# Windowed attention, MLP and a spectral long convolution over image tokens

A Trainium2 kernel in Tile, and a series of changes to it. Each change is traced through the code, then its result is given.

For each of four images, `step(k)` pipelines windowed attention: TensorE forms logits and weighted sums, ScalarE takes exponentials, VectorE and GpSimd normalise, and `finish_image` adds the MLP and writes token spectra to `ud0` and `ud`. The convolution then walks 31 chunks of eight frequencies, of which the first three are padding. `make` contracts `mc` with the filter spectra into a `g` tile through PSUM banks of `ps_g`, and `product` multiplies it with the token spectra in `ps_y` and stores the sums in `yd`. The last part loads `yd` into two ring tiles that reuse the `g` slots, applies in-place butterflies on VectorE, and accumulates the inverse transform in eight PSUM banks before adding the residual and storing `out`. Tile derives the waits from tile accesses and slot releases, and `manual_schedule` fixes program order up to `order.close()`.

## The inputs

The reference program's inputs, by name, type and shape:

~~~text
x: float32 [4, 56, 56, 128]
L0_conv_ln1_w: float32 [128]
L0_conv_ln1_b: float32 [128]
L0_conv_w_qkv: float32 [128, 384]
L0_conv_b_qkv: float32 [384]
L0_conv_rpb: float32 [4, 49]
L0_conv_w_proj: float32 [128, 128]
L0_conv_b_proj: float32 [128]
L0_conv_ln2_w: float32 [128]
L0_conv_ln2_b: float32 [128]
L0_conv_w_fc1: float32 [128, 512]
L0_conv_b_fc1: float32 [512]
L0_conv_w_fc2: float32 [512, 128]
L0_conv_b_fc2: float32 [128]
L1_attn_Wq: float32 [128, 128]
L1_attn_bq: float32 [128]
L1_attn_Wk: float32 [128, 128]
L1_attn_bk: float32 [128]
L1_attn_Wv: float32 [128, 128]
L1_attn_bv: float32 [128]
L1_ffn_sigma: float32 [16]
L1_ffn_phi: float32 [4096, 16]
L1_ffn_M_u: float32 [4, 3, 128, 128]
L1_ffn_M_phi_plus: float32 [4, 16, 128, 128]
L1_ffn_M_phi_minus: float32 [4, 16, 128, 128]
L1_ffn_log_weights: float32 [4]
L1_ffn_gumbel: float32 [4]
~~~

## The kernel

This version passes the check below. Parts that the changes do not touch are left out, as marked.

~~~python
import itertools
from contextlib import ExitStack
import concourse.bass as bass
import concourse.tile as tile
from concourse import mybir
from concourse.masks import make_identity
from concourse._compat import with_exitstack
FP = mybir.dt.float32
AF = mybir.ActivationFunctionType
ALU = mybir.AluOpType
AX = mybir.AxisListType
PSUM = bass.MemoryType.PSUM
DRAM = bass.MemoryType.DRAM
B, H, W, C = 4, 56, 56, 128
T = H * W
NH, HD, WIN, PAD = 4, 32, 7, 3
HP, WP = H + 2 * PAD, W + 2 * PAD
HID = 4 * C
TP = 2 * W
NT = T // TP
NG = 7
GR = H // NG
GT = GR * W
XQ = GT // TP
QC = 14
NQ = W // QC
TQ = GR * QC
KR, KC = GR + 2 * PAD, QC + 2 * PAD
KEYS = KR * KC
KAT = (0, 6, 8)
CK = 6 * KC
MK = 2 * KC
MID = 64
NEG = -1.0e30
NK, NSEG, NLAG = 16, 4, 3
NP = 4
N = T // NP
NF = (T + N) // 2
PH = 8
L = N // PH
R = NF // PH
RT = (0, R - C)
SLOTS = (0, 6, 4, 2, 1, 7, 5, 3)
BACK = ((0, 2, 4, 6), (1, 5), (3, 7))
FC = 8
NCH = -(-R // FC)
SKIP = NCH * FC - R
FB = 4
CW = FC * PH * 2
RW = 2 * FC * NCH
ROOT = 0.5**0.5
EPS = 1e-5
@with_exitstack
def conv_attn_hybrid_kernel(ctx: ExitStack, tc: tile.TileContext, a: dict, out: bass.AP):
    nc = tc.nc
    cpool = ctx.enter_context(tc.tile_pool(name="const", bufs=1))
    dram = ctx.enter_context(tc.tile_pool(name="scratch", bufs=1, space=DRAM))
    xd = dram.tile([B, T, C], FP, name="xd")
    ud0 = dram.tile([C, NP * B, CW], FP, name="ud0")
    ud = dram.tile([C, (NCH - 1) * NP * B * CW + 1024], FP, name="ud")
    ud_of = ud[:, : (NCH - 1) * NP * B * CW].rearrange("c (g n w) -> c g n w", g=NCH - 1, w=CW)
    pd = dram.tile([2 * NK, NCH * CW], FP, name="pd")
    yd = dram.tile([2, R, C + 8, C], FP, name="yd")
    front = ExitStack()
    fp = front.enter_context(tc.tile_pool(name="front", bufs=1))
    attention = ExitStack()
    ap = attention.enter_context(tc.tile_pool(name="attention", bufs=1, side="right"))
    ps_s = front.enter_context(tc.tile_pool(name="ps_s", bufs=4, space=PSUM))
    ps_m = front.enter_context(tc.tile_pool(name="ps_m", bufs=3, space=PSUM))
    ps_a = front.enter_context(tc.tile_pool(name="ps_a", bufs=1, space=PSUM))
    order = ExitStack()
    order.enter_context(tc.manual_schedule())
    def bank(name):
        return ps_s.tile([C, 512], FP, tag="s", name=name)
    def load(pool, name, shape, src, queue=None, tag=None, bufs=1):
        t = pool.tile(shape, FP, tag=tag or name, name=name, bufs=bufs)
        (queue or nc.scalar).dma_start(t, src)
        return t
    def column(pool, name):
        return load(pool, name + "_col", [C, 1], a[name].unsqueeze(1))
    places = [fp.tile([C, NG, GT], FP, name=f"x{i}") for i in range(2)]
    xs = [places[b % 2] for b in range(B)]
    def fetch(b, groups=range(NG)):
        for g in groups:
            nc.sync.dma_start(xs[b][:, g], a["x"][b, :, g])
# ... lines 86 to 95 left out
    eps = cpool.tile([C, 1], FP, name="eps")
    nc.gpsimd.memset(eps, EPS)
    ident = cpool.tile([C, C], FP, name="ident")
    make_identity(nc, ident)
    kt = ap.tile([C, HP, WP], FP, name="kt")
    strips = ap.tile([C, NQ, HP + 1, KC], FP, name="strips")
    heads = [ap.tile([TQ, NH, MID], FP, name=f"heads{i}") for i in range(2)]
    twice = [ap.tile([C, NQ, 2, MID], FP, name=f"twice{i}") for i in range(2)]
    middle = [ap.tile([C, C], FP, name=f"middle{i}") for i in range(4)]
# ... lines 105 to 108 left out
    w_qkv = ap.tile([C, 3 * C], FP, name="w_qkv")
    b_qkv = ap.tile([C, 2], FP, name="b_qkv")
    vbias = ap.tile([CK, 3, 3, C], FP, name="vbias")
    mbias = ap.tile([C, 3, C], FP, name="mbias")
    def fold(dst, w0, n, ln_w, name):
        if ln_w is not None:
            nc.vector.tensor_scalar(w0, w0, ln_w, None, ALU.mult)
        ps = bank(f"fold_{name}")
        nc.tensor.matmul(ps[:, :n], center, w0, start=True, stop=True)
        nc.vector.tensor_copy(dst, ps[:, :n])
    def shifted(dst, w0, n, ln_b, b0, name):
        ps = bank(f"shift_{name}")
        for i in range(n):
            nc.tensor.matmul(
                ps[:, i : i + 1], w0[:, i * C : (i + 1) * C], ln_b, start=True, stop=True
            )
        nc.vector.tensor_add(dst, ps[:, :n], b0)
# ... lines 126 to 153 left out
    w_fc1 = fp.tile([C, HID], FP, name="w_fc1")
    b_fc1 = fp.tile([C, 4], FP, name="b_fc1")
    w_l = fp.tile([C, 3, C], FP, name="w_l")
    gate = cpool.tile([C, 2, 4], FP, name="gate")
    weights = cpool.tile([C, 4], FP, name="weights")
    mask = cpool.tile([C, NSEG], FP, name="mask")
    on = cpool.tile([C, NP], FP, name="on")
    mus = fp.tile([C, NSEG, NLAG, C], FP, name="mus")
    late = {}
    def setup_loads():
# ... lines 164 to 173 left out
        wl0 = fp.tile([C, 3, C], FP, tag="xf", name="wl0", bufs=2)
# ... lines 175 to 182 left out
        both = fp.tile([C, 2 * C * NP + 6 * C], FP, tag="ln", name="filters_in")
# ... lines 184 to 189 left out
    def setup_dense():
        shifted(b_fc1, late["fc10"], 4, late["ln2_b"], late["bfc10"], "fc1")
        fold(w_fc1, late["fc10"], HID, late["ln2_w"], "fc1")
        fold(
            w_l.rearrange("c i e -> c (i e)"),
            late["wl0"].rearrange("c i e -> c (i e)"),
            3 * C,
            None,
            "l",
        )
    def setup_gates():
        def small(n, name):
            return fp.tile([C, n], FP, name=name)
# ... lines 203 to 241 left out
        for i in range(4):
            mu = fp.tile([C, NLAG, C], FP, tag="t", name=f"mu{i}", bufs=3)
# ... lines 244 to 250 left out
    def segment(token):
        return 0 if token < T // 8 else 1 if token < T // 4 else 2 if token < T // 2 else 3
    PHASES = (0, 4, 1, 5, 2, 6, 3, 7)
    def waves(order=PHASES, pool=fp, bufs=5):
        todo = [(j, p) for j in range(NP) for p in order]
        ready = []
        for n in range(len(todo) + bufs - 1):
            if n < len(todo):
                t = pool.tile([L, RW], FP, tag="tab", name=f"tab{n}", bufs=bufs)
                nc.sync.dma_start(t, a["tab"][todo[n]])
                ready.append(t)
            if n >= bufs - 1:
                yield ready.pop(0)
    def evens(eng, e, y, out):
        def all_of(v):
            last = " ".join("nf"[: len(v.shape) - 3])
            return v.rearrange(f"c p r {last} -> c (p r) {last}")
        eng.tensor_tensor(all_of(e[:, :2]), all_of(y[:, :2]), all_of(y[:, 2:]), ALU.add)
        eng.tensor_tensor(e[:, 2], y[:, 0], y[:, 2], ALU.subtract)
        eng.tensor_tensor(e[:, 3, 0], y[:, 3, 1], y[:, 1, 1], ALU.subtract)
        eng.tensor_tensor(e[:, 3, 1], y[:, 1, 0], y[:, 3, 0], ALU.subtract)
        if len(e.shape) > 4:
            e = e.rearrange("c p r n f -> c p r (n f)")
        eng.tensor_tensor(out[:, :2], e[:, ::2], e[:, 1::2], ALU.add)
        eng.tensor_tensor(out[:, 2:], e[:, ::2], e[:, 1::2], ALU.subtract)
    def odds(eng, o, y):
        t, sd, q = o[:, 0], o[:, 1], o[:, 2]
        eng.tensor_tensor(t[:, 0, 0], y[:, 0, 0], y[:, 2, 1], ALU.add)
        eng.tensor_tensor(t[:, 0, 1], y[:, 0, 1], y[:, 2, 0], ALU.subtract)
        eng.tensor_tensor(t[:, 1, 0], y[:, 0, 0], y[:, 2, 1], ALU.subtract)
        eng.tensor_tensor(t[:, 1, 1], y[:, 0, 1], y[:, 2, 0], ALU.add)
        eng.tensor_tensor(sd[:, 0], y[:, 1], y[:, 3], ALU.add)
        eng.tensor_tensor(sd[:, 1], y[:, 1], y[:, 3], ALU.subtract)
        eng.tensor_tensor(q[:, 0, 0], sd[:, 1, 0], sd[:, 0, 1], ALU.add)
        eng.tensor_tensor(q[:, 0, 1], sd[:, 1, 1], sd[:, 0, 0], ALU.subtract)
        eng.tensor_tensor(q[:, 1, 0], sd[:, 1, 0], sd[:, 0, 1], ALU.subtract)
        eng.tensor_tensor(q[:, 1, 1], sd[:, 1, 1], sd[:, 0, 0], ALU.add)
    def filters():
        tab = itertools.chain([late["wave"]], late["waves"])
        sums = fp.tile([C, RW], FP, tag="tw", name="fsums", bufs=3)
# ... lines 291 to 307 left out
        phi = fp.tile([2 * NK, NCH, PH, 2, FC], FP, tag="ab", name="phi")
# ... lines 309 to 327 left out
    BATCHES = ((0, 1, 2, 3), (4, 5, 6))
    def temp(name):
        return fp.tile([C, GT], FP, tag="t", name=name, bufs=3)
    def stats(view, n, rs, keep=None):
        for r, batch in enumerate(BATCHES):
            sqs = []
            for g in batch:
                xm = bank(f"xm_{n}_{g}")
                nc.tensor.matmul(xm[:, :GT], center, view(g), start=True, stop=True)
                sq = fp.tile([C, GT], FP, tag="sq", name=f"sq_{n}_{g}", bufs=4)
# ... lines 338 to 368 left out
    def busy(n):
        for _ in range(n if spare else 0):
            nc.tensor.matmul(
                spare[-1][:, GT:], ident, ident[:, : 512 - GT], start=True, stop=True,
                skip_group_check=True,
            )
# ... lines 375 to 391 left out
    def rsqrt_tile(n):
        return fp.tile([C, GT], FP, tag="rsa" if n[0] == "a" else "rs", name=f"rs_{n}")
    def tiles(flat):
        return flat.rearrange("c (t h w) -> c t h w", t=NQ, h=GR)
    rs1 = {}
    def start_image(b):
        rs1[b] = rsqrt_tile(f"a{b}")
        yield from stats(lambda g: xs[b][:, g], f"a{b}", rs1[b])
    def keys(b, r):
        def emit(g, rb):
            here = slice(PAD + GR * g, PAD + GR * g + GR)
            inner = strips[:, :, here, PAD : PAD + QC]
            nc.vector.tensor_tensor(inner, tiles(rb), tiles(xs[b][:, g]), ALU.mult)
            nc.gpsimd.tensor_copy(
                strips[:, 1:, here, :PAD], strips[:, : NQ - 1, here, QC : QC + PAD]
            )
            nc.gpsimd.tensor_copy(
                strips[:, : NQ - 1, here, PAD + QC :], strips[:, 1:, here, PAD : 2 * PAD]
            )
# ... lines 411 to 426 left out
    def queries(b, g):
# ... lines 428 to 432 left out
        qts[b, g] = ap.tile([C, GT], FP, tag="qt", name=f"qt_{b}_{g}", bufs=2)
# ... lines 434 to 440 left out
    def normed(b, n):
        return fp.tile([C, NLAG - 1 + T], FP, tag="ln", name=f"ln_{n}{b}")
    def finish_image(b, own=None):
        x = xs[b]
        def roots(n):
            if own is None:
                return rsqrt_tile(f"{n}{b}")
            return [
                own.tile([C, GT], FP, tag=f"rs{r}", name=f"rs_{n}{b}_{r}") for r in range(2)
            ]
# ... lines 451 to 453 left out
        hts = {}
        def into(ln, off=0):
            def emit(g, rb):
                at = off + g * GT
                nc.vector.tensor_tensor(ln[:, at : at + GT], rb, x[:, g], ALU.mult)
            return emit
        def mlp(g):
            if g:
                po = bank(f"pf_{b}_{g - 1}")
            for i in range(4):
# ... lines 464 to 471 left out
                if g < NG:
# ... lines 473 to 480 left out
                    ht = fp.tile([C, GT], FP, tag="h", name=f"h_{b}_{g}_{i}", bufs=5)
# ... lines 482 to 500 left out
        part = fp.tile([C, NG], FP, tag="part", name=f"part_{b}")
# ... lines 502 to 517 left out
        kv = fp.tile([C, 2], FP, tag="kv", name=f"kv_{b}")
# ... lines 519 to 529 left out
        def raster(flat):
            return flat.rearrange("c (t h w) -> c h t w", t=NQ, h=GR)
# ... lines 532 to 543 left out
        def scale(g, rb):
            u = ut[:, off + g * GT : off + (g + 1) * GT]
            nc.vector.tensor_tensor(u, rb, u, ALU.mult)
# ... lines 547 to 570 left out
        def residual(g):
            pf = ps_s.tile([TP, XQ, C], FP, tag="s", name=f"pf_{b}_{g}")
            for t in range(XQ):
                nc.tensor.transpose(pf[:, t, :], xr[g][:, t::XQ], ident)
            if own:
                xf = cp.tile([TP, XQ, C], FP, tag=f"ys{g % 2}", name=f"xf_{b}_{g}")
            else:
                xf = fp.tile([TP, XQ, C], FP, tag="xf", name=f"xf_{b}_{g}", bufs=2)
# ... lines 579 to 584 left out
        def last_steps(groups):
            for g in groups:
                recent(g)
                yield 2.3
                if g:
                    residual(g - 1)
                    yield 0.5
        ab = fp.tile([C, NCH, PH, 2 * FC], FP, tag="ab", name=f"ab_{b}")
        abs_of = (own.tile([C, NCH, PH, 2 * FC], FP, name="ab2") if own else ab, ab)
        for j in range(NP):
            before, ab = abs_of[(j + 1) % 2], abs_of[j % 2]
            toks = []
            for half in range(2):
                ps = ps_s.tile([L, 4, C], FP, tag="s", name=f"pt_{b}_{j}_{half}")
# ... lines 599 to 608 left out
                toks.append(fp.tile([L, 4, C], FP, tag="tok", name=f"tok_{b}_{j}_{half}", bufs=3))
                nc.scalar.copy(toks[half], ps)
                yield 0.4
            for i, p in enumerate(PHASES):
# ... lines 613 to 617 left out
                if p >= 4 and not (own and p == 6):
                    w = fp.tile([C, NCH, 2 * FC], FP, tag="tw", name=f"w_{b}_{j}_{p}", bufs=3)
                    nc.scalar.copy(w, src)
                    nc.gpsimd.tensor_tensor(s, s, w, ALU.add)
                    if p % 2:
                        w = fp.tile([C, NCH, 2 * FC], FP, tag="tw", name=f"wr_{b}_{j}_{p}", bufs=3)
# ... lines 624 to 637 left out
            nc.sync.dma_start(ud0[:, B * j + b], spectrum[:, 0])
            nc.sync.dma_start(ud_of[:, :, B * j + b], spectrum[:, 1:])
            if b < B - 1:
                yield from last_steps(range(2 * j, min(2 * j + 2, NG)))
# ... lines 642 to 646 left out
    STEPS = B * NG * NQ
    inflight = {}
    def place(k):
        b, rest = divmod(k, NG * NQ)
        g, t = divmod(rest, NQ)
        return b, g, t
    def logits(k):
        b, g, t = place(k)
        r0, c0 = GR * g, QC * t
        p = ap.tile([TQ, NH, KEYS], FP, tag="p", name=f"p_{k}", bufs=3)
        low = ap.tile([TQ, NH], FP, tag="low", name=f"low_{k}", bufs=3)
        den = ap.tile([TQ, NH], FP, tag="den", name=f"den_{k}", bufs=3)
        pls = [bank(f"pl_{k}_{h}") for h in range(NH)]
        for h in range(NH):
            hs = slice(HD * h, HD * h + HD)
            nc.tensor.matmul(
                pls[h][:TQ, :KEYS],
                qts[b, g][hs, t * TQ : (t + 1) * TQ],
# ... lines 665 to 682 left out
    def exps(k):
        f = inflight[k]
        for h in range(NH):
            nc.scalar.activation(
                f["p"][:, h, :],
                f["p"][:, h, :],
                AF.Exp,
                bias=f["low"][:, h : h + 1],
                scale=-1.0,
                accum_out=f["den"][:, h : h + 1],
            )
    def shares(k):
        f = inflight[k]
        nc.vector.reciprocal(f["den"], f["den"])
        for h in range(NH):
            nc.gpsimd.tensor_scalar(
                f["p"][:, h, :], f["p"][:, h, :], f["den"][:, h : h + 1], 1.0, ALU.mult, ALU.mult
            )
        nc.gpsimd.tensor_copy(heads[k % 2][:, :, :MK], f["p"][:, :, CK : CK + MK])
    def turn(k):
        f = inflight[k]
        f["ppt"], f["pt"] = [], []
        for c in range(3):
            rows_of, n = (C, NH // 2) if c == 1 else (CK, NH)
            ppt = ps_m.tile([rows_of, n, TQ], FP, tag="m", name=f"ppt_{k}_{c}")
            for i in range(n):
                if c == 1:
                    of = heads[k % 2][:, 2 * i : 2 * i + 2].rearrange("q h k -> q (h k)")
                else:
                    of = f["p"][:, i, KC * KAT[c] : KC * KAT[c] + CK]
                nc.tensor.transpose(ppt[:, i, :], of, ident[:TQ, :TQ])
            f["ppt"].append(ppt)
            f["pt"].append(
                ap.tile([rows_of, n, TQ], FP, tag=f"pt{c}", name=f"pt_{k}_{c}", bufs=2)
            )
    def turned(k, c, copy):
        copy(inflight[k]["pt"][c], inflight[k]["ppt"][c])
    shared = {}
    def values(k):
# ... lines 722 to 724 left out
        pv = ps_m.tile([C, 4, C], FP, tag="m", name=f"pv_{k}")
        outer = (2,) if g else (0, 2)
        for c in (1, *outer):
            at = r0 + KAT[c]
            nc.tensor.matmul(
                pv[: C if c == 1 else CK, c, :],
                twice[(NG * b + g) % 2][:, t] if c == 1 else strips[:, t, at : at + 6],
                w_qkv[:, 2 * C :],
                start=True,
                stop=True,
            )
        n = len(outer)
        v = ap.tile([CK, n, C], FP, tag=f"v{n}", name=f"v_{k}", bufs=7 if g else 4)
        i = 2 if g == NG - 1 else 1
# ... lines 739 to 743 left out
        def of(x, i):
            here = slice(MID * i, MID * i + MK)
            return x[here].rearrange("k (a b d) -> k b a d", a=2, b=2)[:, i]
        for i in range(2):
            nc.vector.tensor_tensor(of(m, i), of(pv[:, 1], i), of(mbias[:, j], i), ALU.add)
# ... lines 749 to 751 left out
    def sums(k):
        b, g, t = place(k)
        f = inflight.pop(k)
        if t == 0:
            pavs[b, g] = ps_a.tile([C, 512], FP, tag="av", name=f"pav_{b}_{g}")
            spare.append(pavs[b, g])
        for c in range(3):
            for h in range(NH):
                hs = slice(HD * h, HD * h + HD)
                nc.tensor.matmul(
                    pavs[b, g][hs, t * TQ : (t + 1) * TQ],
                    f["v"][c][:, hs],
# ... lines 764 to 767 left out
                )
    added = set()
    def gathered(b, g):
        att = ap.tile([C, GT], FP, tag="att", name=f"att_{b}_{g}")
        nc.scalar.copy(att, pavs.pop((b, g))[:, :GT])
        return att
    def projected(b, g, att):
        po = bank(f"po_{b}_{g}")
        nc.tensor.matmul(po[:, :GT], late["w_proj"], att, start=True, stop=True)
        x = xs[b]
        nc.vector.scalar_tensor_tensor(
            x[:, g], po[:, :GT], late["b_proj"], x[:, g], ALU.add, ALU.add
        )
        added.add((b, g))
    def step(k):
        end = None
        if k >= 2 and (k - 2) % NQ == NQ - 1:
            end = place(k - 2)[:2]
        if 0 <= k + 1 < STEPS:
            shares(k + 1)
        if end:
            att = gathered(*end)
        if 0 <= k < STEPS:
            turn(k)
            turned(k, 0, nc.scalar.copy)
            turned(k, 1, nc.scalar.copy)
            turned(k, 2, nc.vector.tensor_copy)
        if k + 2 < STEPS:
            logits(k + 2)
            lows(k + 2)
            exps(k + 2)
        if 0 <= k - 1 < STEPS:
            sums(k - 1)
        if 0 <= k + 1 < STEPS:
            values(k + 1)
        if end:
            projected(*end, att)
    def run(units):
        for _ in units:
            pass
# ... lines 808 to 814 left out
    PER = NG * NQ
    for b in range(B):
# ... lines 817 to 838 left out
        for n in range(PER):
            step(PER * b + n)
            due = cost * (n + 1) / (PER - 3)
            while units is not None and spent <= due:
                if held is None:
                    held = next(units, "end")
                if held == "end":
                    units = None
                elif held == "image":
                    if (b - 1, NG - 1) not in added:
                        break
                    held = None
                elif held == "step":
                    held = None
                    break
                elif held == "keys":
                    if n < 19:
                        break
                    held = None
                else:
                    spent += held
                    held = None
            if n == PER - 3 and units is not None:
                run(u for u in units)
                units = None
            ahead = PER * b + n + 3
            if ahead < STEPS and ahead % NQ == 0:
                queries(*place(ahead)[:2])
    for k in (STEPS, STEPS + 1):
        step(k)
    attention.close()
    mpool = ctx.enter_context(tc.tile_pool(name="matrices", bufs=1, side="right"))
    mc = mpool.tile([C, C // 4, C], FP, name="mc")
    def matrices(wp):
        wide = C // 4 * C // 4
        flat = mc.rearrange("c e d -> c (e d)")
        for sl in range(4):
            cols = slice(sl * wide, (sl + 1) * wide)
            for i in range(4):
                for s, name in enumerate(("M_phi_plus", "M_phi_minus")):
                    t = wp.tile([C, wide], FP, tag="mat", name=f"mat_{sl}_{i}_{s}", bufs=6)
                    nc.sync.dma_start(t, a[name][i][:, cols])
                    if i == 0 and s == 0:
                        nc.vector.tensor_scalar(
                            flat[:, cols], t, gate[:, 0, 0:1], None, ALU.mult
                        )
                    else:
                        nc.vector.scalar_tensor_tensor(
# ... lines 887 to 889 left out
                            flat[:, cols],
                            ALU.mult,
                            ALU.add,
                        )
                    yield
    filters_in, fetched, made, spectra, sums = {}, {}, {}, {}, {}
    def fetch_tokens(c):
        n = NP * B
        x = cp.tile([C, n, CW], FP, tag="xc", name=f"xc{c}")
        src = ud_of[:, c - 1] if c else ud0
        for part in (slice(n),) if c else (slice(n - B), slice(n - B, n)):
            nc.sync.dma_start(x[:, part], src[:, part])
        fetched[c] = x
    def tokens(c):
        if c:
            fetch_tokens(c)
        n, x = NP * B, fetched.pop(c)
        y = x.rearrange("c n (p r f) -> c p r n f", r=2, f=FC)
        gp = nc.gpsimd
        of, tag, bufs = [C, 3, 2, 2, n, FC], *(("od", 1) if c else ("v", 2))
        if c == 0:
            od = cp.tile(of, FP, tag=tag, name=f"od{c}", bufs=bufs)
        v = cp.tile([C, 3, n * FC, PH], FP, tag="v", name=f"v{c}")
        w = v[:, 1:].rearrange("c r k m -> c m r k")
        ev = cp.tile([C, 4, 2, n, FC], FP, tag="od", name=f"ev{c}", bufs=1)
        evens(gp if c else nc.vector, ev, y[:, :4], w[:, :4])
        if c:
            od = cp.tile(of, FP, tag=tag, name=f"od{c}", bufs=bufs)
        odds(gp, od, y[:, 4:])
        od = od.rearrange("c i p r n f -> c i p r (n f)")
        gp.tensor_tensor(w[:, 4:6], od[:, 0], od[:, 2], ALU.add)
        gp.tensor_tensor(w[:, 6:], od[:, 0], od[:, 2], ALU.subtract)
        gp.tensor_scalar(v[:, 0], v[:, 2], -1.0, 1.0, ALU.mult, ALU.mult)
        spectra[c] = v
    def filters_of(k):
        t = cp.tile([C, FB * CW], FP, tag="ph", name=f"ph{k}")
        n = min(FB, NCH - FB * k) * CW
        for rg in range(4):
            (nc.scalar if k else nc.sync).dma_start(
                t[32 * rg : 32 * rg + 32, :n], pd[:, FB * CW * k : FB * CW * k + n]
            )
        filters_in[k] = t
    def make(c, u):
        if u == 0:
            made[c] = gpools[c % 2].tile([C, CW, C], FP, tag="g", name=f"g{c}")
        g, t, at = made[c], filters_in[c // FB], c % FB * CW
        banks = [ps_g.tile([C, 4, CW], FP, tag="g", name=f"pg_{c}_{u}_{i}") for i in range(4)]
        for q in range(4):
            for rg in range(4):
                r = slice(32 * rg, 32 * rg + 32)
                nc.tensor.matmul(
                    banks[rg][:, q, :],
                    mc[r, 4 * u + q, :],
                    t[r, at : at + CW],
                    start=True,
                    stop=True,
                )
        for rg in range(4):
            into = g[:, :, 32 * rg + 4 * u : 32 * rg + 4 * u + 4]
            src = banks[rg].rearrange("c q n -> c n q")
            if c == 0:
                into, src = (
                    z.rearrange("c (x f) q -> c x f q", f=FC)[:, :, SKIP:] for z in (into, src)
                )
            if rg % 2:
                nc.scalar.copy(into, src)
            else:
                nc.vector.tensor_copy(into, src)
    def weights(v, r, f, m):
        return v[:, r : r + 2].rearrange("c r (n f) m -> c f m (r n)", f=FC)[:, f, m]
    def product(c, part):
        v, g = spectra[c], made[c]
        f0 = part // 4 * 4
        h, skip = part // 2 % 2, max(SKIP - f0, 0) if c == 0 else 0
        if part % 2 == 0:
            sums[0] = ps_y.tile([C, 4, C], FP, tag="y", name=f"py_{c}_{part}")
        py, f1 = sums[0], f0 + part % 2 * 2
        for f in range(max(f1, f0 + skip), f1 + 2):
            for r in range(2):
                for m in range(4):
                    slot = SLOTS.index(4 * h + m)
                    nc.tensor.matmul(
                        py[32 * m : 32 * m + 32, f - f0, :],
                        weights(v, 1 - r, f, slot),
                        g[:, (2 * slot + r) * FC + f, :],
                        start=(r == 0),
                        stop=(r == 1),
                    )
        if part % 2 == 0:
            return
        if h == 0:
            sums[1] = cp.tile([C, 4, C], FP, tag="ya", name=f"ya_{c}_{part}", bufs=1)
            nc.scalar.copy(sums[1][:, skip:], py[:, skip:])
            return
        for i, op in enumerate((ALU.add, ALU.subtract)):
            ys = cp.tile([C, 4, C], FP, tag=f"ys{i}", name=f"ys_{c}_{part}_{i}")
            nc.vector.tensor_tensor(ys[:, skip:], sums[1][:, skip:], py[:, skip:], op)
            at = FC * c + f0 - SKIP
            (nc.scalar if c == NCH - 1 else nc.sync).dma_start(
                yd[i, at + skip : at + 4, :C].rearrange("f q e -> q f e"), ys[:, skip:]
            )
    ring, ready, waves_back = [], {}, {}
    PAIR = 2 * B * C
    def ring_tile():
        name = f"ring{len(ring)}"
        pool = gpools[(NCH + len(ring)) % 2]
        ring.append(pool.tile([C, 2, 4, 2, PAIR], FP, tag="g", name=name))
    def fetch_back(pair, par, fh):
        y = ring[fh][:, 1 - par]
        for m in range(4):
            for r in range(2):
                row = 16 * (2 * m + r) + 8 * pair
                nc.sync.dma_start(
                    y[:, m, r],
                    yd[par, RT[fh] : RT[fh] + C, row : row + 8].rearrange("f n e -> f (n e)"),
                )
        return y.rearrange("f m s (j x) -> f j m s x", j=2)
    def odd_waves(pair, fh, pool=None):
        if pool is None:
            t = mc.rearrange("c e d -> c (e d)")[:, : 32 * L]
        else:
            t = pool.tile([C, 32 * L], FP, tag="io", name=f"io_{pair}_{fh}")
        nc.scalar.dma_start(t, a["itab_odd"][pair, fh])
        return t.rearrange("f (j k m r p n) -> f j k m r p n", j=2, k=2, m=2, r=2, p=2)
    chunks = ExitStack()
    with tc.tile_pool(name="last", bufs=1, side="right") as own, tc.tile_pool(
        name="weigh", bufs=1, side="right"
    ) as wp:
        extra, due, last = matrices(wp), 0.0, finish_image(B - 1, own)
        for spent in last:
            if spent == "spectra":
# ... lines 1021 to 1026 left out
    cp = chunks.enter_context(tc.tile_pool(name="w3", bufs=2, side="right"))
    filters_of(0)
    fetch_tokens(0)
    for n, _ in enumerate(last):
        if n == 2 * NG - 3:
            tokens(0)
    busy(6)
    front.close()
    gpools = [ctx.enter_context(tc.tile_pool(name=f"wg{i}", bufs=1)) for i in range(2)]
    ps_g = chunks.enter_context(tc.tile_pool(name="ps_g", bufs=6, space=PSUM))
    ps_y = chunks.enter_context(tc.tile_pool(name="ps_y", bufs=2, space=PSUM))
    for u in range(8):
        make(0, u)
    order.close()
    for c in range(NCH):
        if c + 1 < NCH:
            if (c + 1) % FB == 0:
                filters_of((c + 1) // FB)
            tokens(c + 1)
        else:
            waves_back[0] = odd_waves(0, 0)
            ring_tile()
            for par in (1, 0):
                ready[par] = fetch_back(0, par, 0)
        for u in range(8):
            if c + 1 < NCH:
                make(c + 1, u)
            product(c, u)
    chunks.close()
    tokens_out = out.rearrange("b n p c -> b (n p) c")
    with tc.tile_pool(name="w4", bufs=1) as wp, tc.tile_pool(
        name="ps_t", bufs=8, space=PSUM
    ) as ps_t:
        ring_tile()
        def butterfly(u, v):
            nc.vector.tensor_tensor(u, u, v, ALU.add)
            nc.vector.scalar_tensor_tensor(v, v, -2.0, u, ALU.mult, ALU.add)
        def even(y):
            butterfly(
                y[:, :2].rearrange("f m s x -> f (m s) x"),
                y[:, 2:].rearrange("f m s x -> f (m s) x"),
            )
            butterfly(y[:, 0], y[:, 1])
            butterfly(y[:, 2, 0], y[:, 3, 1])
            butterfly(y[:, 2, 1], y[:, 3, 0])
            return (
                [y[:, 0, 0], y[:, 0, 1]],
                [y[:, 3, 1], y[:, 2, 1]],
                [y[:, 1, 0], y[:, 1, 1]],
                [y[:, 2, 0], y[:, 3, 0]],
            )
        def odd(y):
            butterfly(y[:, :2, 0], y[:, 2:, 1])
            butterfly(y[:, :2, 1], y[:, 2:, 0])
            return (
                [y[:, 2, 1], y[:, 0, 1], y[:, 3, 1], y[:, 1, 1]],
                [y[:, 0, 0], y[:, 2, 0], y[:, 1, 0], y[:, 3, 0]],
            )
        def products(pair, phases, terms, xos, dst):
            banks = {}
            for fh in range(2):
                for j, p, *what in phases:
                    if fh == 0:
                        banks[j, p] = ps_t.tile([L, B, C], FP, tag="t", name=f"pi_{pair}_{j}_{p}")
                    of = terms(fh, j, *what)
                    for k, (it, z) in enumerate(of):
                        nc.tensor.matmul(
                            banks[j, p],
                            it,
                            z,
                            start=(fh == 0 and k == 0),
                            stop=(fh == 1 and k == len(of) - 1),
                        )
                    yield
                    if fh == 0:
                        continue
                    xo = xos[j][:, :, p, :]
                    o = 2 * pair + j
                    nc.vector.scalar_tensor_tensor(
                        xo, banks[j, p], on[:L, o : o + 1], xo, ALU.mult, ALU.add
                    )
                    if dst and p == 6:
                        nc.scalar.dma_start(dst[j], xos[j].rearrange("n b p e -> n b (p e)"))
        odd_phases = [
            (j, p, kind, i) for j in range(2) for kind in (0, 1) for i, p in enumerate(BACK[1 + kind])
        ]
        even_phases = [(j, p, i) for j in range(2) for i, p in enumerate(BACK[0])]
        behind = iter(())
        for pair in range(2):
            here, into = (
                [
                    d[:, N * o : N * (o + 1)].rearrange("b (n p) e -> n b (p e)", p=PH)
                    for o in (2 * pair, 2 * pair + 1)
                ]
                for d in (xd, tokens_out)
            )
            ys, xos = {}, []
            ios = [
                waves_back[0] if pair == 0 else odd_waves(pair, 0),
                odd_waves(pair, 1, wp),
            ]
            ys[1, 0] = fetch_back(pair, 1, 0) if pair else ready[1]
            ys[1, 1] = fetch_back(pair, 1, 1)
            ies = []
            def even_loads():
                for fh in range(2):
                    t = wp.tile([C, 16 * L], FP, tag=f"ie{fh}", name=f"ie_{pair}_{fh}")
                    nc.scalar.dma_start(t, a["itab_even"][pair, fh])
                    ies.append(t.rearrange("f (j p r n) -> f j p r n", j=2, p=4, r=2))
                ys[0, 0] = fetch_back(pair, 0, 0) if pair else ready[0]
                ys[0, 1] = fetch_back(pair, 0, 1)
                for j in range(2):
                    xo = wp.tile([L, B, PH, C], FP, tag=f"xo{j}", name=f"xo_{pair}_{j}")
                    for b in range(B):
                        nc.sync.dma_start(
                            xo[:, b].rearrange("n p e -> n (p e)"), here[j][:, b]
                        )
                    xos.append(xo)
            if pair == 0:
                even_loads()
            for par, step, phases in ((1, odd, odd_phases), (0, even, even_phases)):
                zs = {}
                for fh in range(2):
                    for j in range(2):
                        zs[fh, j] = step(ys[par, fh][:, j])
                        for _ in range(4):
                            next(behind, None)
                for _ in behind:
                    pass
                if par and pair:
                    even_loads()
                def terms(fh, j, *what, zs=zs, ios=ios, ies=ies):
                    if len(what) > 1:
                        kind, i = what
                        return [
                            (ios[fh][:, j, kind, m, r, i], zs[fh, j][kind][2 * m + r])
                            for m in range(2)
                            for r in range(2)
                        ]
                    return [(ies[fh][:, j, what[0], r], zs[fh, j][what[0]][r]) for r in range(2)]
                behind = products(pair, phases, terms, xos, None if par else into)
        for _ in behind:
            pass
_RENAMED = {"L0_conv_": 8, "L1_attn_": 8, "L1_ffn_": 7}
def _laid_out(inputs):
    import numpy as np
    a = {}
    for name, v in inputs.items():
        cut = next((n for p, n in _RENAMED.items() if name.startswith(p)), 0)
        a[name[cut:]] = np.asarray(v)
    x = a["x"].reshape(B, NG, GR, NQ, QC, C)
# ... lines 1178 to 1180 left out
    inside = (i >= 0) & (i < WIN) & (j >= 0) & (j < WIN)
    at = np.where(inside, i * WIN + j, 0)
    rpb = np.where(inside[..., None], a["rpb"].T[at], np.float32(NEG))
    a["rpb"] = rpb.reshape(TQ, KEYS, NH).transpose(0, 2, 1)
    phi = a.pop("phi")[:T].reshape(NP, L, PH // 2, 2, NK)
# ... lines 1186 to 1192 left out
    a["sigma"] = np.tile(a["sigma"], 8).reshape(C, 1)
# ... lines 1194 to 1197 left out
    first = np.tile(np.eye(32, 2, dtype=np.float32), (4, 1))
    a["rows"] = np.repeat(first[:, :, None], C, axis=2)
    valid = np.zeros((1, 3, 3, 6, KC), np.float32)
    for i, (r0, r1) in enumerate(((PAD, 6), (0, 6), (0, 6 - PAD))):
        for j, (c0, c1) in enumerate(((PAD, KC), (0, KC), (0, KC - PAD))):
            valid[0, i, j, r0:r1, c0:c1] = 1
    a["valid"] = valid.reshape(1, 3, 3, CK)
    a["sign"] = np.tile(np.repeat(np.float32([1, -1]), NK), 4).reshape(C, 1)
    t = np.arange(T).reshape(NP, L, PH)
    wave = 2 * np.pi / NF * (t[..., None] * (4 * np.arange(R) + 1) % (4 * NF)) / 4
    tab = np.stack([np.cos(wave), -np.sin(wave)], 3)
    full = np.zeros((NP, L, PH, 2, NCH * FC))
    full[..., SKIP:] = tab
    full = full.reshape(NP, L, PH, 2, NCH, FC).transpose(0, 2, 1, 4, 3, 5)
    a["tab"] = full.reshape(NP, PH, L, RW).astype(np.float32)
    second = wave + 2 * np.pi * R * (t % NF)[..., None] / NF
    both = np.stack([tab, np.stack([np.cos(second), -np.sin(second)], 3)], 4) / NF
    for name, kinds, m in (("itab_even", BACK[:1], 1), ("itab_odd", BACK[1:], 2)):
        inv = np.zeros((NP // 2, 2, C, 2, len(kinds), m, 2, len(kinds[0]), L))
        for k, ps in enumerate(kinds):
            of = both[:, :, ps, :, :m].reshape(NP // 2, 2, L, len(ps), 2, m, R)
            for i in range(2):
                part = of[..., RT[i] : RT[i] + C].transpose(0, 6, 1, 5, 4, 3, 2).copy()
                part[:, : i * (C - RT[1])] = 0
                if m == 1:
                    part = part.transpose(0, 1, 2, 3, 5, 4, 6).reshape(
                        NP // 2, -1, 2, 1, 2, len(ps), L
                    )
                inv[:, i, :, :, k] = part
        a[name] = inv.reshape(NP // 2, 2, C, -1).astype(np.float32)
    turn = 2 * np.pi / PH * np.outer(np.arange(PH), SLOTS)
    mix = np.stack([np.cos(turn), np.sin(turn), -np.sin(turn)])
    full = np.zeros((3, 4, 2, NK, PH, 2, NK))
# ... lines 1231 to 1234 left out
    a["cut"] = (np.arange(C) >= T // 8 // PH).astype(np.float32).reshape(C, 1)
    return a
def kernel(**inputs):
    import numpy as np
    import concourse.bacc as bacc
    from concourse.bass_utils import run_bass_kernel_spmd
    nc = bacc.Bacc("TRN2", target_bir_lowering=False, num_devices=1)
    arrays, aps = {}, {}
    for name, v in _laid_out(inputs).items():
        v = np.ascontiguousarray(v)
        arrays[f"in_{name}"] = v
        aps[name] = nc.dram_tensor(
            f"in_{name}", v.shape, mybir.dt.from_np(v.dtype), kind="ExternalInput"
        ).ap()
    out = nc.dram_tensor("out", (B, NT, TP, C), FP, kind="ExternalOutput").ap()
    with tile.TileContext(nc) as tc:
        conv_attn_hybrid_kernel(tc, aps, out)
    r = run_bass_kernel_spmd(nc, [arrays], core_ids=[0])
    return r.results[0]["out"].reshape(B, H, W, C)
~~~

## The check

Each version is built for the chip and then run in the instruction-level simulator with its race detector on. The run must end, and the outputs must be finite and agree with the reference within bounds. A version can fail by a data race (a PSUM bank conflict among them), a semaphore race, a deadlock, NaN or inf, wrong values, a read of memory that it has not written, or a refusal by the build. The simulator fills memory that was never written with NaN and refuses most reads of bytes that still belong to an earlier tile. Tile gives a tile its slot at its first write; tiles of one tag take their slots in the order in which the code first writes them, while other ready work may be reordered; a deadlock over slots is found when the kernel is built.

## Change 1, to the kernel above

~~~diff
--- before.py
+++ after.py
@@ -994,23 +994,55 @@
         name = f"ring{len(ring)}"
         pool = gpools[(NCH + len(ring)) % 2]
         ring.append(pool.tile([C, 2, 4, 2, PAIR], FP, tag="g", name=name))
-    def fetch_back(pair, par, fh):
+    def fetch_back(pair, par, fh, parts=1):
         y = ring[fh][:, 1 - par]
-        for m in range(4):
-            for r in range(2):
-                row = 16 * (2 * m + r) + 8 * pair
-                nc.sync.dma_start(
-                    y[:, m, r],
-                    yd[par, RT[fh] : RT[fh] + C, row : row + 8].rearrange("f n e -> f (n e)"),
-                )
+        n = 8 // parts
+        for part in range(parts):
+            for m in range(4):
+                for r in range(2):
+                    row = 16 * (2 * m + r) + 8 * pair + n * part
+                    nc.sync.dma_start(
+                        y[:, m, r, n * C * part : n * C * (part + 1)],
+                        yd[par, RT[fh] : RT[fh] + C, row : row + n].rearrange("f n e -> f (n e)"),
+                    )
         return y.rearrange("f m s (j x) -> f j m s x", j=2)
-    def odd_waves(pair, fh, pool=None):
+    def odd_waves(pair, fh, pool=None, parts=1):
         if pool is None:
             t = mc.rearrange("c e d -> c (e d)")[:, : 32 * L]
         else:
             t = pool.tile([C, 32 * L], FP, tag="io", name=f"io_{pair}_{fh}")
-        nc.scalar.dma_start(t, a["itab_odd"][pair, fh])
+        n = 32 * L // parts
+        for part in range(parts):
+            here = slice(n * part, n * (part + 1))
+            nc.scalar.dma_start(t[:, here], a["itab_odd"][pair, fh][:, here])
         return t.rearrange("f (j k m r p n) -> f j k m r p n", j=2, k=2, m=2, r=2, p=2)
+    def butterfly(u, v):
+        added = nc.vector.tensor_tensor(u, u, v, ALU.add)
+        taken = nc.vector.scalar_tensor_tensor(v, v, -2.0, u, ALU.mult, ALU.add)
+        return added, taken
+    def even(y):
+        butterfly(
+            y[:, :2].rearrange("f m s x -> f (m s) x"),
+            y[:, 2:].rearrange("f m s x -> f (m s) x"),
+        )
+        butterfly(y[:, 0], y[:, 1])
+        butterfly(y[:, 2, 0], y[:, 3, 1])
+        butterfly(y[:, 2, 1], y[:, 3, 0])
+        return (
+            [y[:, 0, 0], y[:, 0, 1]],
+            [y[:, 3, 1], y[:, 2, 1]],
+            [y[:, 1, 0], y[:, 1, 1]],
+            [y[:, 2, 0], y[:, 3, 0]],
+        )
+    def odd(y, hold=False):
+        for r in range(2):
+            for i in butterfly(y[:, :2, r], y[:, 2:, 1 - r]):
+                if hold:
+                    tc.keep_in_program_order(i)
+        return (
+            [y[:, 2, 1], y[:, 0, 1], y[:, 3, 1], y[:, 1, 1]],
+            [y[:, 0, 0], y[:, 2, 0], y[:, 1, 0], y[:, 3, 0]],
+        )
     chunks = ExitStack()
     with tc.tile_pool(name="last", bufs=1, side="right") as own, tc.tile_pool(
         name="weigh", bufs=1, side="right"
@@ -1033,8 +1065,8 @@
     busy(6)
     front.close()
     gpools = [ctx.enter_context(tc.tile_pool(name=f"wg{i}", bufs=1)) for i in range(2)]
-    ps_g = chunks.enter_context(tc.tile_pool(name="ps_g", bufs=6, space=PSUM))
-    ps_y = chunks.enter_context(tc.tile_pool(name="ps_y", bufs=2, space=PSUM))
+    ps_g = ctx.enter_context(tc.tile_pool(name="ps_g", bufs=6, space=PSUM))
+    ps_y = ctx.enter_context(tc.tile_pool(name="ps_y", bufs=2, space=PSUM))
     for u in range(8):
         make(0, u)
     order.close()
@@ -1044,50 +1076,27 @@
                 filters_of((c + 1) // FB)
             tokens(c + 1)
         else:
-            waves_back[0] = odd_waves(0, 0)
+            waves_back[0] = odd_waves(0, 0, parts=2)
             ring_tile()
             for par in (1, 0):
-                ready[par] = fetch_back(0, par, 0)
+                ready[par] = fetch_back(0, par, 0, 1 + par)
         for u in range(8):
             if c + 1 < NCH:
                 make(c + 1, u)
             product(c, u)
+            if c + 1 == NCH and u == 5:
+                first = odd(ready[1][:, 0], hold=False)
     chunks.close()
     tokens_out = out.rearrange("b n p c -> b (n p) c")
-    with tc.tile_pool(name="w4", bufs=1) as wp, tc.tile_pool(
-        name="ps_t", bufs=8, space=PSUM
-    ) as ps_t:
+    with tc.tile_pool(name="w4", bufs=1) as wp:
         ring_tile()
-        def butterfly(u, v):
-            nc.vector.tensor_tensor(u, u, v, ALU.add)
-            nc.vector.scalar_tensor_tensor(v, v, -2.0, u, ALU.mult, ALU.add)
-        def even(y):
-            butterfly(
-                y[:, :2].rearrange("f m s x -> f (m s) x"),
-                y[:, 2:].rearrange("f m s x -> f (m s) x"),
-            )
-            butterfly(y[:, 0], y[:, 1])
-            butterfly(y[:, 2, 0], y[:, 3, 1])
-            butterfly(y[:, 2, 1], y[:, 3, 0])
-            return (
-                [y[:, 0, 0], y[:, 0, 1]],
-                [y[:, 3, 1], y[:, 2, 1]],
-                [y[:, 1, 0], y[:, 1, 1]],
-                [y[:, 2, 0], y[:, 3, 0]],
-            )
-        def odd(y):
-            butterfly(y[:, :2, 0], y[:, 2:, 1])
-            butterfly(y[:, :2, 1], y[:, 2:, 0])
-            return (
-                [y[:, 2, 1], y[:, 0, 1], y[:, 3, 1], y[:, 1, 1]],
-                [y[:, 0, 0], y[:, 2, 0], y[:, 1, 0], y[:, 3, 0]],
-            )
         def products(pair, phases, terms, xos, dst):
             banks = {}
             for fh in range(2):
                 for j, p, *what in phases:
                     if fh == 0:
-                        banks[j, p] = ps_t.tile([L, B, C], FP, tag="t", name=f"pi_{pair}_{j}_{p}")
+                        pool, tag = (ps_g, "g") if len(banks) < 6 else (ps_y, "y")
+                        banks[j, p] = pool.tile([L, B, C], FP, tag=tag, name=f"pi_{pair}_{j}_{p}")
                     of = terms(fh, j, *what)
                     for k, (it, z) in enumerate(of):
                         nc.tensor.matmul(
@@ -1148,6 +1157,9 @@
                 zs = {}
                 for fh in range(2):
                     for j in range(2):
+                        if (pair, par, fh, j) == (0, 1, 0, 0):
+                            zs[fh, j] = first
+                            continue
                         zs[fh, j] = step(ys[par, fh][:, j])
                         for _ in range(4):
                             next(behind, None)
~~~

The change splits some loads into parts, moves the first `odd` step of pair 0 into the last chunk, and takes the banks of `products` from `ps_g` and `ps_y` instead of `ps_t`. Two things are to be checked: whether the early `odd` reads only landed `ready[1]` data and runs once on that half, and whether eight `pi_` tiles per pass always find released slots.

`fetch_back(0, par, 0, 1 + par)` uses `n = 4` for `par = 1`, so each part fills 4 × 128 = 512 of the 1024 columns of `PAIR`; part 0 is exactly the `j = 0` half. It reads `yd` rows 0 to 127. Chunk `c` ends at row 8c + 4, so chunk 16 writes the last of these, and chunk 30 writes only 237 to 244. `ring[0]` takes the slot of `g29`, whose readers `product(29, u)` stand earlier. `odd` reads the loaded bytes, so Tile makes it wait for those transfers. Later the `(0, 1, 0, 0)` branch stores `first` and continues, so that half is transformed once.

Both phase lists have eight entries. `len(banks) < 6` sends six one-bank tiles to the six slots of `ps_g` and two to the two of `ps_y`. The earlier `pg_` and `py_` tiles are emptied by copies and adds that stand before. `for _ in behind:` drains one pass, with its `scalar_tensor_tensor` reads, before the next `products` starts, so each slot's reader precedes its reuse.

Verdict: it passes the check.

Result: the version passed the check.

## Change 2, to the kernel above

~~~diff
--- before.py
+++ after.py
@@ -929,60 +929,88 @@
                 t[32 * rg : 32 * rg + 32, :n], pd[:, FB * CW * k : FB * CW * k + n]
             )
         filters_in[k] = t
-    def make(c, u):
-        if u == 0:
+    RUNS = (3, 3, 3, 3, 2, 2)
+    def make(c, k):
+        if k == 0:
             made[c] = gpools[c % 2].tile([C, CW, C], FP, tag="g", name=f"g{c}")
         g, t, at = made[c], filters_in[c // FB], c % FB * CW
-        banks = [ps_g.tile([C, 4, CW], FP, tag="g", name=f"pg_{c}_{u}_{i}") for i in range(4)]
-        for q in range(4):
-            for rg in range(4):
-                r = slice(32 * rg, 32 * rg + 32)
-                nc.tensor.matmul(
-                    banks[rg][:, q, :],
-                    mc[r, 4 * u + q, :],
-                    t[r, at : at + CW],
-                    start=True,
-                    stop=True,
+        i, banks = 2 * sum(RUNS[:k]), {}
+        if RUNS[k] == 3:
+            todo = [
+                (rg, x, q0 + q, i + col + q)
+                for group in (
+                    ((0, "e", 0, 4), (1, "b", 0, 0), (2, "f", 0, 4), (3, "d", 0, 0)),
+                    ((0, "a", 0, 0), (1, "b", 2, 2), (2, "c", 0, 0), (3, "d", 2, 2)),
+                    ((0, "a", 2, 2), (1, "e", 2, 4), (2, "c", 2, 2), (3, "f", 2, 4)),
                 )
-        for rg in range(4):
-            into = g[:, :, 32 * rg + 4 * u : 32 * rg + 4 * u + 4]
-            src = banks[rg].rearrange("c q n -> c n q")
+                for q in range(2)
+                for rg, x, q0, col in group
+            ]
+            out_of = {"b": 1, "d": 3, "e": 0, "f": 2, "a": 0, "c": 2}
+        else:
+            todo = [(rg, "abcd"[rg], q, i + q) for q in range(4) for rg in range(4)]
+            out_of = {"a": 0, "b": 1, "c": 2, "d": 3}
+        for x in out_of:
+            banks[x] = ps_g.tile([C, 4, CW], FP, tag="g", name=f"pg_{c}_{k}_{x}")
+        for rg, x, q, col in todo:
+            r = slice(32 * rg, 32 * rg + 32)
+            nc.tensor.matmul(
+                banks[x][:, q, :], mc[r, col, :], t[r, at : at + CW], start=True, stop=True
+            )
+        by_group = g.rearrange("c n (r e) -> c r n e", r=4)
+        for n, (x, rg) in enumerate(out_of.items()):
+            if x in "ef":
+                into = by_group[:, rg : rg + 2, :, i + 4 : i + 6]
+                src = banks[x].rearrange("c (r q) n -> c r n q", r=2)
+            else:
+                into = by_group[:, rg : rg + 1, :, i : i + 4]
+                src = banks[x].rearrange("c (r q) n -> c r n q", r=1)
             if c == 0:
-                into, src = (
-                    z.rearrange("c (x f) q -> c x f q", f=FC)[:, :, SKIP:] for z in (into, src)
-                )
-            if rg % 2:
-                nc.scalar.copy(into, src)
+                for r in range(into.shape[1]):
+                    evict(n, *(
+                        z[:, r].rearrange("c (x f) q -> c x f q", f=FC)[:, :, SKIP:]
+                        for z in (into, src)
+                    ))
+            elif x in "ef":
+                evict(n, into, src)
             else:
-                nc.vector.tensor_copy(into, src)
+                evict(n, into[:, 0], src[:, 0])
+    def evict(n, into, src):
+        if n % 2:
+            nc.vector.tensor_copy(into, src)
+        else:
+            nc.scalar.copy(into, src)
     def weights(v, r, f, m):
         return v[:, r : r + 2].rearrange("c r (n f) m -> c f m (r n)", f=FC)[:, f, m]
-    def product(c, part):
+    PARTS = [(f, h) for f0 in (0, 4) for h in range(2) for f in range(f0, f0 + 4)]
+    def product(c, k):
+        for f, h in PARTS[sum(RUNS[:k]) : sum(RUNS[: k + 1])]:
+            frequency(c, f, h)
+    def frequency(c, f, h):
         v, g = spectra[c], made[c]
-        f0 = part // 4 * 4
-        h, skip = part // 2 % 2, max(SKIP - f0, 0) if c == 0 else 0
-        if part % 2 == 0:
-            sums[0] = ps_y.tile([C, 4, C], FP, tag="y", name=f"py_{c}_{part}")
-        py, f1 = sums[0], f0 + part % 2 * 2
-        for f in range(max(f1, f0 + skip), f1 + 2):
-            for r in range(2):
-                for m in range(4):
-                    slot = SLOTS.index(4 * h + m)
-                    nc.tensor.matmul(
-                        py[32 * m : 32 * m + 32, f - f0, :],
-                        weights(v, 1 - r, f, slot),
-                        g[:, (2 * slot + r) * FC + f, :],
-                        start=(r == 0),
-                        stop=(r == 1),
-                    )
-        if part % 2 == 0:
+        f0 = f // 4 * 4
+        skip = max(SKIP - f0, 0) if c == 0 else 0
+        if f == f0:
+            sums[0] = ps_y.tile([C, 4, C], FP, tag="y", name=f"py_{c}_{f}_{h}")
+        py = sums[0]
+        for r in range(2 if f >= f0 + skip else 0):
+            for m in range(4):
+                slot = SLOTS.index(4 * h + m)
+                nc.tensor.matmul(
+                    py[32 * m : 32 * m + 32, f - f0, :],
+                    weights(v, 1 - r, f, slot),
+                    g[:, (2 * slot + r) * FC + f, :],
+                    start=(r == 0),
+                    stop=(r == 1),
+                )
+        if f < f0 + 3:
             return
         if h == 0:
-            sums[1] = cp.tile([C, 4, C], FP, tag="ya", name=f"ya_{c}_{part}", bufs=1)
+            sums[1] = cp.tile([C, 4, C], FP, tag="ya", name=f"ya_{c}_{f}", bufs=1)
             nc.scalar.copy(sums[1][:, skip:], py[:, skip:])
             return
         for i, op in enumerate((ALU.add, ALU.subtract)):
-            ys = cp.tile([C, 4, C], FP, tag=f"ys{i}", name=f"ys_{c}_{part}_{i}")
+            ys = cp.tile([C, 4, C], FP, tag=f"ys{i}", name=f"ys_{c}_{f}_{i}")
             nc.vector.tensor_tensor(ys[:, skip:], sums[1][:, skip:], py[:, skip:], op)
             at = FC * c + f0 - SKIP
             (nc.scalar if c == NCH - 1 else nc.sync).dma_start(
@@ -1035,8 +1063,8 @@
     gpools = [ctx.enter_context(tc.tile_pool(name=f"wg{i}", bufs=1)) for i in range(2)]
     ps_g = chunks.enter_context(tc.tile_pool(name="ps_g", bufs=6, space=PSUM))
     ps_y = chunks.enter_context(tc.tile_pool(name="ps_y", bufs=2, space=PSUM))
-    for u in range(8):
-        make(0, u)
+    for k in range(len(RUNS)):
+        make(0, k)
     order.close()
     for c in range(NCH):
         if c + 1 < NCH:
@@ -1048,10 +1076,10 @@
             ring_tile()
             for par in (1, 0):
                 ready[par] = fetch_back(0, par, 0)
-        for u in range(8):
+        for k in range(len(RUNS)):
             if c + 1 < NCH:
-                make(c + 1, u)
-            product(c, u)
+                make(c + 1, k)
+            product(c, k)
     chunks.close()
     tokens_out = out.rearrange("b n p c -> b (n p) c")
     with tc.tile_pool(name="w4", bufs=1) as wp, tc.tile_pool(
~~~

The change regroups `make` and `product` from eight rounds into six and lets two row groups share each of the banks `e` and `f`. Two things are to be checked: whether matmuls of different row groups never write one bank of `ps_g` at the same time, and whether `todo` and `out_of` bring every column of `mc` to its own place in `g`.

In `make(0, 0)`, `RUNS[0]` is 3 and `todo` holds 24 matmuls. The first group writes `banks["e"]` columns `q` 0 and 1 with `rg = 0`, stationary partitions 0-31, as matmuls 0 and 4. The third group writes `q` 2 and 3 of the same tile with `rg = 1`, partitions 32-63, as matmuls 17 and 21. All four cover 128 output partitions and 128 fp32 columns of one bank.

Matmuls 5 to 16 lie between, all on TensorE, and nothing between 4 and 17 makes TensorE wait until 4 has finished: the evictions stand after the whole loop in the code, and no matmul of this loop waits for them. The Trainium skill's PSUM page says different row tiles may not access one bank at the same time and leaves the synchronisation to software; queue order is not such a wait. Matmul 17 on `pg_0_0_e` makes the first unordered pair, with matmul 4; `f` repeats it with row groups 2 and 3.

The columns themselves are right: `i` runs 0, 6, 12, 18, 24, 28, and `e` unpacks by `(r q)` into `i + 4` and `i + 5` of groups 0 and 1. The bank is raced.

Verdict: it fails with a data race.

Result: the version failed with a data race.

~~~text
PsumBankConflict: PSUM bank conflict (core 0): PE WRITE(pg_0_0_e_11979) and the earlier PE WRITE(pg_0_0_e_11979) both use PSUM bank 0, partitions 0-31, and nothing orders them: the earlier instruction is PE instruction #4568 and engine PE is only synchronized with PE instructions through #4557. PSUM collision: two Tensor Engine matmuls from different row tiles (stationary operands at SBUF partitions 0 and 32, tiling mode 32x128) write the same PSUM bank quadrant (partitions 0-127 and 0-127) without ordering. The PE array runs different row tiles of one tiling mode concurrently; on trn2 this is NRT error 1004 (PSUM_COLLISION) at 4 or more fp32 columns per matmul and silently wrong sums at 1-2 columns. Order the two with a semaphore wait, or put them on different banks. (neuron-cc's scheduler fences such pairs, in a pass concourse does not run; Tile serializes the accesses to each PSUM bank.)
[cut]
~~~

## Change 3, on top of change 1

~~~diff
--- before.py
+++ after.py
@@ -1157,9 +1157,6 @@
                 zs = {}
                 for fh in range(2):
                     for j in range(2):
-                        if (pair, par, fh, j) == (0, 1, 0, 0):
-                            zs[fh, j] = first
-                            continue
                         zs[fh, j] = step(ys[par, fh][:, j])
                         for _ in range(4):
                             next(behind, None)
~~~

The change removes the branch that stores `first` in `zs[0, 0]`, so the loop calls `step` for every `fh` and `j`. Two things are to be checked: whether the `j = 0` half of `ys[1, 0]` for pair 0 passes through the in-place `odd` exactly once before `terms` reads it, and whether the added `next(behind, None)` calls leave the order of `products` intact.

`first = odd(ready[1][:, 0], hold=False)` still runs at `u == 5` of the last chunk and rewrites the `j = 0` half of `ring[0][:, 0]` in place. For pair 0, `ys[1, 0]` is `ready[1]`, the same bytes with no load in between. The loop's `step(ys[par, fh][:, j])` at `fh = 0`, `j = 0` runs `odd` on them a second time, and Tile orders it after the first.

One `butterfly` turns (u, v) into (u + v, u − v), since `v` becomes −2v + (u + v). The second turns that into (2u, 2v). `terms` then takes `zs[0, 0]` views that should hold sums and differences but hold twice the loaded values: `y[:, 2, 1]` is doubled instead of `y[:, 0, 0]` minus itself.

The added `next(behind, None)` calls meet `iter(())` and do nothing; the later passes keep their 16 calls for 16 yields. So only the data is wrong: frequencies 0 to 127 enter wrongly into phases 1, 5, 3 and 7 of block 0, tokens 0 to 783, for all four images.

Verdict: it gives wrong values.

Result: the version gave wrong values.

~~~text
output 0 (4, 56, 56, 128): relative error 5.610e-02 (under 2e-2 is asked for); farthest at (3, 11, 49, 98): 461.93756103515625 for 204.42193603515625
~~~
